# A change to a kernel

A Trainium2 kernel in raw Bass. Each change is traced through the code before it is run; then its result is given, and at the end why.

## The inputs

From the reference program:

~~~python
kernel_name = 'mk_sandwich_d2_jaxref_r8_576b14'
~~~

The reference program's inputs, by name, type and shape:

~~~text
L0_attn_x: float32 [8, 512, 128]
L0_attn_Wq: float32 [4, 128, 128]
L0_attn_bq: float32 [4, 128]
L0_attn_Wk: float32 [4, 128, 128]
L0_attn_bk: float32 [4, 128]
L0_attn_Wv: float32 [4, 128, 128]
L0_attn_bv: float32 [4, 128]
L0_attn_Wo: float32 [4, 128, 128]
L0_attn_bo: float32 [4, 128]
L0_attn_ln1_s: float32 [4, 128]
L0_attn_ln1_b: float32 [4, 128]
L0_attn_W1: float32 [4, 128, 512]
L0_attn_b1: float32 [4, 512]
L0_attn_W2: float32 [4, 512, 128]
L0_attn_b2: float32 [4, 128]
L0_attn_ln2_s: float32 [4, 128]
L0_attn_ln2_b: float32 [4, 128]
L0_ffn_ln_gamma: float32 [128]
L0_ffn_ln_beta: float32 [128]
L0_ffn_fc1_q: int32 [128, 512]
L0_ffn_fc1_scales: float32 [1, 512]
L0_ffn_fc1_bias: float32 [512]
L0_ffn_fc2_q: int32 [512, 128]
L0_ffn_fc2_scales: float32 [4, 128]
L0_ffn_fc2_bias: float32 [128]
L1_attn_W_r: float32 [128, 128]
L1_attn_W_i: float32 [128, 128]
L1_attn_lambd: float32 [128]
L1_ffn_w_gate: float32 [352, 128]
L1_ffn_w_up: float32 [352, 128]
L1_ffn_w_down: float32 [128, 352]
~~~

## The kernel

This version passes the check below. Parts that the changes do not touch are left out, as marked.

~~~python
from contextlib import ExitStack
import concourse.bass as bass
from concourse import mybir
ALU = mybir.AluOpType
ACT = mybir.ActivationFunctionType
AX = mybir.AxisListType
F32 = mybir.dt.float32
F32R = mybir.dt.float32r
I32 = mybir.dt.int32
ds = bass.ds
P = 128
NB = 8
S = 512
C = S // P
BLOCKS = 4
FF = 512
K = FF // P
INNER = 352
JW = [128, 128, 96]
QB = 16
XB = P // QB
HB = INNER // QB
EPS_IN, EPS = 1e-6, 1e-5
QSTEPS = 9
A_BQ, A_BK, A_BV, A_COLS = 384, 385, 386, 387
B_W1, B_W2 = P, P + FF
B_BO, B_S1, B_C1, B_B1, B_B2, B_S2, B_C2, B_COLS = 1152, 1153, 1154, 1155, 1159, 1160, 1161, 1162
LN_BLOCKS = NB
PAIRS = NB // 2
LN_FFN = 0
LN_SCAN = LN_FFN + 4 * PAIRS
LN_OUT = NB + 2 * NB * BLOCKS
def sandwich(nc, x, wa, wb, wri, vecs, q1, q2, s1, s2, b2, wgu, wd, out):
    with ExitStack() as ctx:
        def sb(name, shape, dt=F32):
            return ctx.enter_context(nc.sbuf_tensor(name, shape, dt))
        def sem(name):
            return ctx.enter_context(nc.semaphore(name))
        res = sb("res", [P, NB * S])
        xT = sb("xT", [P, NB * S])
        vT = sb("vT", [P, NB * S])
        rT = sb("rT", [P, NB * S])
        iT = sb("iT", [P, NB * S])
        wa_sb = sb("wa_sb", [P, A_COLS])
        wb_sb = sb("wb_sb", [P, B_COLS])
        wri_sb = sb("wri_sb", [P, 2, P])
        wriT = sb("wriT", [P, 2, P])
# ... lines 48 to 75 left out
        pmv = sb("pmv", [P, 2, 2 * C, 2])
        pve = sb("pve", [P, 2, 2 * C])
        prs = sb("prs", [P, 2, 2 * C])
        prs2 = sb("prs2", [P, 2, 2 * C])
        att = sb("att", [P, 10, S])
        eK, eQ, Q, Kf, inv = ([att[:, 2 * n + p, :] for p in range(2)] for n in range(5))
        ksum = sb("ksum", [P, 2])
        kv = sb("kv", [P, 2])
        a1 = sb("a1", [P, S])
        r1 = sb("r1", [P, S])
        n1 = sb("n1", [P, S])
        x1T = [sb(f"x1T{p}", [P, S]) for p in range(2)]
        hS = [sb(f"hS{p}", [P, S]) for p in range(2)]
        fS = sb("fS", [P, S])
        r2 = sb("r2", [P, S])
        n2 = sb("n2", [P, S])
        cp = [sb(f"cp{p}", [P, S]) for p in range(2)]
        nrm = [n1, r2]
        nrd = [x1T[0], x1T[1]]
        xn1 = [sb(f"xn1_{p}", [P, S]) for p in range(2)]
        xnb = [q1_sb[:].bitcast(F32), q2_sb[:].rearrange("p k d -> p (k d)").bitcast(F32)]
        xh = [sb(f"xh{p}", [P, S]) for p in range(2)]
        xe = [hS[0], hS[1]]
        hT = [sb(f"hT{p}", [P, S]) for p in range(2)]
        w1h, w1l = sb("w1h", [P, FF], F32R), sb("w1l", [P, FF], F32R)
        x1h = [sb(f"x1h{p}", [P, S], F32R) for p in range(2)]
        x1l = [sb(f"x1l{p}", [P, S], F32R) for p in range(2)]
        y = [att[:, K * p:K * p + K, :] for p in range(2)]
        rr = [s1_sb, s2_sb[:].rearrange("p k d -> p (k d)")]
        sg = [sb(f"sg{p}", [P, INNER]) for p in range(2)]
        inner = [[t[:, p * C * INNER:(p + 1) * C * INNER].rearrange("p (c n) -> p c n", c=C) for p in range(2)]
                 for t in (iT, rT)]
        hb, hq = inner
        hqT = [fS, a1, r1]
        nmr = sb("nmr", [P, 2, C])
        amax = sb("amax", [P, C * HB])
        scl = [sb(f"scl{p}", [P, C * HB]) for p in range(2)]
# ... lines 113 to 117 left out
        bank = [ctx.enter_context(nc.psum_tensor(f"bank{n}", [P, S], F32)) for n in range(8)]
        names = """waits_passed wa_in wb_in wri_in vec_in ffn_in fp4_in out_sent
            ident_ready const_ready zero_ready
            stats_read stats_ready var_ready rstd_ready norm_done r_turned x_turned xT_ready
            wri_turned wri_ready
            bias1_ready bias_ready k_done q_done v_done kneg_done qneg_done kexp_done qexp_done
            qround_done k_ready qkv_used log_done inv_done vT_ready
            wo_done g1_done g2_done h_done hg_done f_done fg_done sum1_done sum2_done x1_ready w1h_ready w1l_ready x1h_ready x1l_ready
            w1f_step pstats_read pstats_ready pvar_ready prstd_ready prs2_step
            x4_copied a_turned a_normed a_added xn1_ready xh_ready h_turned hT_ready silu_done z_done
# ... lines 128 to 134 left out
        def tok(ap):
            return ap.rearrange("p (c d) -> p c d", c=C)
        def row(t, b):
            return t[:, ds(b * S, S)]
        def wait(eng, name, value):
            eng.wait_ge(s[name], value)
            eng.sem_inc(s["waits_passed"], 1)
        def blocked(t, blocks):
            return t[:, 0:blocks * QB].rearrange("p (n e) -> p n e", e=QB)
        def spread(t, blocks):
            return t[:, 0:blocks].unsqueeze(2).broadcast_to([P, blocks, QB])
        block = ctx.enter_context(nc.Block())
        @block.sync
        def _(sp):
            for b in range(NB):
                sp.dma_start(tok(row(res, b)), x[b].rearrange("(c p) d -> p c d", p=P)).then_inc(x_in[b], 16)
                if b == 1:
                    sp.dma_start(wri_sb[:], wri).then_inc(s["wri_in"], 16)
                    sp.dma_start(wa_sb[:], wa[0]).then_inc(s["wa_in"], 16)
                    sp.dma_start(vec_sb[:], vecs).then_inc(s["vec_in"], 16)
            sp.dma_start(wb_sb[:], wb[0]).then_inc(s["wb_in"], 16)
            sp.dma_start(q1_sb[:], q1).then_inc(s["ffn_in"], 16)
            sp.dma_start(q2_sb[:], q2.rearrange("(k p) d -> p k d", p=P)).then_inc(s["ffn_in"], 16)
# ... lines 158 to 166 left out
            with sp.Fori(1, BLOCKS) as i:
                sp.wait_ge(s["vT_ready"], i * NB)
                sp.dma_start(wa_sb[:], wa[ds(i, 1)].rearrange("o p n -> (o p) n")).then_inc(s["wa_in"], 16)
                sp.wait_ge(s["xT_ready"], i * NB + NB)
                sp.dma_start(wb_sb[:], wb[ds(i, 1)].rearrange("o p n -> (o p) n")).then_inc(s["wb_in"], 16)
            with sp.Fori(0, NB) as b:
                sp.wait_ge(s["o_added"], b + 1)
                sp.dma_start(out[ds(b, 1)].rearrange("o (c p) d -> p (o c) d", p=P),
                             tok(row(res, b))).then_inc(s["out_sent"], 16)
            sp.wait_ge(s["out_sent"], 16 * NB)
        @block.gpsimd
        def _(pool):
# ... lines 179 to 187 left out
            def inv_std(n, slot, eps):
                wait(pool, "stats_ready", n + 1)
                pool.tensor_scalar(ve[:, slot, :], mv[:, slot, :, 1], eps, None, ALU.add).then_inc(s["var_ready"], 1)
                pool.wait_ge(s["var_ready"], n + 1)
                pool.tensor_tensor(rstd[:, slot, :], ve[:, slot, :], nhalf, ALU.pow).then_inc(s["rstd_ready"], 1)
            def inv_std2(m, g):
                wait(pool, "pstats_ready", m + 1)
                pool.tensor_scalar(pve[:, g, :], pmv[:, g, :, 1], EPS, None, ALU.add).then_inc(s["pvar_ready"], 1)
                pool.wait_ge(s["pvar_ready"], m + 1)
                pool.tensor_tensor(prs[:, g, :], pve[:, g, :], nhalf2[:], ALU.pow).then_inc(s["prstd_ready"], 1)
            def add_to_res(done, signal, src, b):
                wait(pool, done, b + 1)
                pool.tensor_tensor(row(res, b), row(res, b), src[:], ALU.add).then_inc(s[signal], 1)
            with pool.Fori(0, NB // 2) as it:
                for p in range(2):
                    inv_std(2 * it + p, p, EPS)
            pool.wait_ge(s["ffn_in"], 80)
            pool.tensor_scalar(w1f[:], q1_sb[:], -128.0, None, ALU.add).then_inc(s["w1f_step"], 1)
            pool.tensor_scalar(w2f[:], q2_sb[:], -128.0, None, ALU.add).then_inc(s["w1f_step"], 1)
            pool.wait_ge(s["w1f_step"], 2)
            pool.tensor_tensor(w1f[:], w1f[:], s1_sb[:], ALU.mult).then_inc(s["w1f_step"], 1)
            pool.tensor_tensor(w2f[:], w2f[:], s2_sb[:], ALU.mult).then_inc(s["w1f_step"], 1)
            pool.tensor_scalar(b2h[:], b2h[:], 0.5, None, ALU.mult).then_inc(s["w1f_step"], 1)
            pool.wait_ge(s["w1f_step"], 5)
            def sum1(t, b):
                wait(pool, "g2_done", t + 1)
                pool.tensor_tensor(r1[:], a1[:], row(xT, b), ALU.add).then_inc(s["sum1_done"], 1)
            def sum2(t, par):
                pool.wait_ge(s["fg_done"], t + 1)
                pool.tensor_tensor(r2[:], fS[:], x1T[par][:], ALU.add).then_inc(s["sum2_done"], 1)
            with pool.Fori(0, BLOCKS) as i:
                t0, n0 = i * NB, i * (2 * NB) + LN_BLOCKS
                w1 = wb_sb[:, B_W1:B_W1 + FF]
                wait(pool, "wb_in", i * 16 + 16)
                pool.tensor_copy(w1h[:], w1).then_inc(s["w1h_ready"], 1)
                pool.wait_ge(s["w1h_ready"], i + 1)
                pool.tensor_tensor(w1l[:], w1, w1h[:].bitcast(F32), ALU.subtract).then_inc(s["w1l_ready"], 1)
                sum1(t0, 0)
                inv_std(n0, 1, EPS_IN)
                sum1(t0 + 1, 1)
                def step(b, par, ln, prev=True, nxt=True, nxt2=True):
                    if prev:
                        sum2(t0 + b - 1, 1 - par)
                    if nxt:
                        inv_std(ln, 1, EPS_IN)
                    if nxt2:
                        sum1(t0 + b + 2, b + 2)
                    if prev:
                        inv_std(ln + int(nxt), 0, EPS_IN)
                step(0, 0, n0 + 1, prev=False)
                with pool.Fori(0, NB // 2 - 2) as j:
                    for u in range(2):
                        step(j * 2 + 1 + u, (1 + u) % 2, n0 + j * 4 + 2 + 2 * u)
                step(NB - 3, 1, n0 + 2 * NB - 6)
                step(NB - 2, 0, n0 + 2 * NB - 4, nxt2=False)
                step(NB - 1, 1, n0 + 2 * NB - 2, nxt=False, nxt2=False)
                sum2(t0 + NB - 1, 1)
                inv_std(n0 + 2 * NB - 1, 0, EPS_IN)
            def norm_of_norm(m, j):
                own = [0]
                def step(ins):
                    own[0] += 1
                    ins.then_inc(s["prs2_step"], 1)
                    wait(pool, "prs2_step", j * 5 + own[0])
                pool.wait_ge(s["prstd_ready"], m + 1)
                step(pool.tensor_tensor(prs2[:, 0, :], prs[:, 0, :], prs[:, 0, :], ALU.mult))
                step(pool.tensor_tensor(prs2[:, 0, :], prs2[:, 0, :], pmv[:, 0, :, 1], ALU.mult))
                step(pool.tensor_scalar(prs2[:, 0, :], prs2[:, 0, :], EPS, None, ALU.add))
                step(pool.tensor_tensor(prs2[:, 0, :], prs2[:, 0, :], nhalf2[:], ALU.pow))
                pool.tensor_tensor(prs2[:, 0, :], prs2[:, 0, :], prs[:, 0, :], ALU.mult).then_inc(s["prs2_step"], 1)
            def ffn_step(j, m, nxt=True, prev=True, body=True):
                if body:
                    for p in range(2):
# ... lines 261 to 263 left out
                        pool.tensor_tensor(tok(xnb[p][:]), tok(xn1[p][:]),
                                           b2h[:].unsqueeze(1).broadcast_to([P, C, P]), ALU.add)\
                            .then_inc(s["xnb_done"], 1)
                if nxt:
# ... lines 268 to 288 left out
            def minus_mean(m, jx):
                pool.wait_ge(s["prstd_ready"], m + 1)
                pool.tensor_tensor(prs2[:, 1, :], prs[:, 1, :], pmv[:, 1, :, 0], ALU.mult)\
                    .then_inc(s["prs2_step"], 1)
                wait(pool, "prs2_step", jx * 2 + (5 * PAIRS + 1))
                pool.tensor_scalar(prs2[:, 1, :], prs2[:, 1, :], -1.0, None, ALU.mult).then_inc(s["prs2_step"], 1)
            def quant_tail(q, m, t, scale, dst, blocks):
                w = blocks * QB
                pool.wait_ge(s["quant_half"], q + 1)
                pool.tensor_tensor(t[:, 0:w], t[:, 0:w], m[:, 0:w], ALU.subtract)\
                    .then_inc(s["quant_sub"], 1)
                pool.wait_ge(s["quant_sub"], q + 1)
                pool.tensor_tensor(dst, blocked(t, blocks), spread(scale, blocks), ALU.mult)\
                    .then_inc(s["quant_done"], 1)
            def scan_step(j, m, prev=True, body=True):
                if body:
                    inv_std2(m, 0)
                if prev:
                    inv_std2(m + int(body), 1)
                    minus_mean(m + int(body), j - 1)
                if body:
                    for p in range(2):
                        add_to_res("s_normed", "s_added", nrm[p], j * 2 + p)
                if prev:
                    for p in range(2):
                        quant_tail(j * 2 + (p - 2), qmx[p], qtx[p], scl[p], blocked(xh[p], C * XB), C * XB)
# ... lines 315 to 318 left out
            def out_norm(b, par):
                n = b + LN_OUT
                inv_std(n, par, EPS)
                pool.wait_ge(s["rstd_ready"], n + 1)
                pool.tensor_tensor(nmr[:, par, :], rstd[:, par, :], mv[:, par, :, 0], ALU.mult)\
                    .then_inc(s["nmr_step"], 1)
                wait(pool, "nmr_step", b * 2 + 1)
                pool.tensor_scalar(nmr[:, par, :], nmr[:, par, :], -1.0, None, ALU.mult).then_inc(s["nmr_step"], 1)
                add_to_res("o_normed", "o_added", nrm[par], b)
            def fp4_step(b, par, prev=True):
                quant_tail(b + NB, qm[par], qt[par], scl[par], hq[par].rearrange("p c (n e) -> p (c n) e", e=QB),
                           C * HB)
                if prev:
                    out_norm(b - 1, 1 - par)
            fp4_step(0, 0, prev=False)
            with pool.Fori(0, NB // 2 - 1) as j:
                for u in range(2):
                    fp4_step(j * 2 + (1 + u), 1 - u)
            fp4_step(NB - 1, 1)
            out_norm(NB - 1, 1)
        @block.scalar
        def _(act):
            act.wait_ge(s["wri_turned"], 1)
            act.activation(wriT[:].rearrange("p w d -> p (w d)"), bank[0][:, 0:2 * P], ACT.Identity)\
               .then_inc(s["wri_ready"], 1)
            with act.Fori(0, NB // 2) as it:
                for p in range(2):
                    wait(act, "x_turned", it * 2 + p + 1)
                    act.activation(row(xT, it * 2 + p), bank[6 + p][:], ACT.Identity).then_inc(s["xT_ready"], 1)
            act.wait_ge(s["const_ready"], 3)
            with act.Fori(0, BLOCKS) as i:
                t0, n0 = i * NB, i * (2 * NB) + LN_BLOCKS
                act.preload_act_table_set("natural_log_exp_and_others")
                act.wait_ge(s["bias_ready"], i + 1)
                def exps(b, par, now, late):
                    if now:
                        act.wait_ge(s["q_done"], t0 + b + 1)
                        act.activation(eQ[par], bank[2 + par][:], ACT.Relu, bias=nbias[:, 0:1], scale=-1.0)\
                           .then_inc(s["qneg_done"], 1)
                        act.wait_ge(s["k_done"], t0 + b + 1)
                        act.activation(eK[par], bank[par][:], ACT.Relu, bias=nbias[:, 1:2], scale=-1.0)\
                           .then_inc(s["kneg_done"], 1)
                        act.wait_ge(s["qneg_done"], t0 + b + 1)
                        act.activation(eQ[par], eQ[par], ACT.Exp, scale=-1.0).then_inc(s["qexp_done"], 1)
                    if late:
                        act.wait_ge(s["k_ready"], t0 + b)
                        act.activation(inv[1 - par], Q[1 - par], ACT.Ln, bias=eps_col[:],
                                       scale=ksum[:, 1 - par:2 - par]).then_inc(s["log_done"], 1)
                    if now:
                        act.wait_ge(s["kneg_done"], t0 + b + 1)
                        act.activation(eK[par], eK[par], ACT.Exp, scale=-1.0).then_inc(s["kexp_done"], 1)
                    if late:
                        act.wait_ge(s["log_done"], t0 + b)
                        act.activation(inv[1 - par], inv[1 - par], ACT.Exp, scale=-1.0)\
                           .then_inc(s["inv_done"], 1)
                exps(0, 0, True, False)
                with act.Fori(0, NB // 2 - 1) as j:
                    for u in range(2):
                        exps(j * 2 + 1 + u, (1 + u) % 2, True, True)
                exps(NB - 1, 1, True, True)
                exps(NB, 0, False, True)
                act.preload_act_table_set("gelu_apprx_tanh_and_others")
                act.wait_ge(s["wb_in"], i * 16 + 16)
                def gelu_a(b):
                    act.wait_ge(s["wo_done"], t0 + b + 1)
                    act.activation(a1[:], bank[0][:], ACT.Gelu_apprx_tanh, bias=wb_sb[:, B_BO:B_BO + 1])\
                       .then_inc(s["g1_done"], 1)
                def gelu_b(b):
                    act.wait_ge(s["g1_done"], t0 + b + 1)
                    act.activation(a1[:], a1[:], ACT.Gelu_apprx_tanh).then_inc(s["g2_done"], 1)
                def gelu_h(b, c):
                    act.wait_ge(s["h_done"], (t0 + b) * 4 + (c + 1))
                    act.activation(hS[c % 2][:], bank[1 + c % 2][:], ACT.Gelu_apprx_tanh,
                                   bias=wb_sb[:, B_B1 + c:B_B1 + c + 1]).then_inc(s["hg_done"], 1)
                def gelu_f(b):
                    act.wait_ge(s["f_done"], t0 + b + 1)
                    act.activation(fS[:], bank[3][:], ACT.Gelu_apprx_tanh, bias=wb_sb[:, B_B2:B_B2 + 1])\
                       .then_inc(s["fg_done"], 1)
                def scale1(n, par):
                    act.wait_ge(s["x_turned"], n + 1)
                    act.activation(x1T[par][:], bank[5][:], ACT.Identity, bias=wb_sb[:, B_C1:B_C1 + 1],
                                   scale=wb_sb[:, B_S1:B_S1 + 1]).then_inc(s["x1_ready"], 1)
                    act.activation(x1h[par][:], bank[5][:], ACT.Identity, bias=wb_sb[:, B_C1:B_C1 + 1],
                                   scale=wb_sb[:, B_S1:B_S1 + 1]).then_inc(s["x1h_ready"], 1)
                def scale2(n, b):
                    wait(act, "x_turned", n + 1)
                    act.activation(row(xT, b), bank[7][:], ACT.Identity, bias=wb_sb[:, B_C2:B_C2 + 1],
                                   scale=wb_sb[:, B_S2:B_S2 + 1]).then_inc(s["xT_ready"], 1)
                def step(b, par, ln, prev=True, prev2=True, nxt=True, nxt2=True):
                    if prev:
                        gelu_f(b - 1)
                    gelu_h(b, 0)
                    gelu_h(b, 1)
                    if nxt2:
                        gelu_a(b + 2)
                        gelu_b(b + 2)
                    if prev2:
                        scale2(ln - 1, b - 2)
                    gelu_h(b, 2)
                    if nxt:
                        scale1(ln, 1 - par)
                    gelu_h(b, 3)
                gelu_a(0)
                gelu_b(0)
                scale1(n0, 0)
                gelu_a(1)
                gelu_b(1)
                step(0, 0, n0 + 1, prev=False, prev2=False)
                step(1, 1, n0 + 2, prev2=False)
                with act.Fori(1, NB // 2 - 1) as j:
                    for u in range(2):
                        step(j * 2 + u, u, n0 + j * 4 + 2 * u)
                step(NB - 2, 0, n0 + 2 * NB - 4, nxt2=False)
                step(NB - 1, 1, n0 + 2 * NB - 2, nxt=False, nxt2=False)
                gelu_f(NB - 1)
                scale2(n0 + 2 * NB - 2, NB - 2)
                scale2(n0 + 2 * NB - 1, NB - 1)
            act.preload_act_table_set("silu_and_others")
            act.wait_ge(s["vec_in"], 16)
            act.wait_ge(s["xT_ready"], NB + NB * BLOCKS)
            def copy_x4(j):
                for p in range(2):
                    act.activation(cp[p][:], row(xT, j * 2 + p), ACT.Identity).then_inc(s["x4_copied"], 1)
            def scale_h(j):
                for p in range(2):
                    act.wait_ge(s["h_turned"], j * 2 + (p + 1))
                    act.activation(hT[p][:], bank[6 + p][:], ACT.Identity, bias=vec_sb[:, 1:2],
                                   scale=vec_sb[:, 0:1]).then_inc(s["hT_ready"], 1)
            def copy_xT(j):
                for p in range(2):
                    wait(act, "e_turned", j * 2 + (p + 1))
                    act.activation(row(xT, j * 2 + p), bank[6 + p][:], ACT.Identity).then_inc(s["xT_ready"], 1)
            def ffn_step(j, nxt=True, prev=True):
                if nxt:
                    copy_x4(j + 1)
                for p in range(2):
                    for k in range(K):
                        act.wait_ge(s["h_done"], j * 8 + (4 * NB * BLOCKS + 4 * p + k + 1))
                        act.activation(y[p][:, k, :], bank[k % 2][:], ACT.Silu,
                                       bias=vec_sb[:, 2 + k:3 + k]).then_inc(s["silu_done"], 1)
                if prev:
                    copy_xT(j - 1)
                if nxt:
                    scale_h(j + 1)
# ... lines 463 to 468 left out
            copy_xT(PAIRS - 1)
            act.preload_act_table_set("natural_log_exp_and_others")
            act.activation(lam[:, 0:1], vec_sb[:, 6:7], ACT.Abs).then_inc(s["lam_step"], 1)
            act.wait_ge(s["lam_step"], 1)
            act.activation(lam[:, 1:2], lam[:, 0:1], ACT.Exp, scale=-1.0).then_inc(s["lam_step"], 1)
            act.wait_ge(s["lam_step"], 2)
            act.activation(lam[:, 2:3], lam[:, 1:2], ACT.Ln, bias=1.0).then_inc(s["lam_step"], 1)
            act.preload_act_table_set("exp_and_others")
            act.wait_ge(s["lamx_step"], 9)
            def gate(b):
                for g, t in enumerate((rT, iT)):
                    wait(act, "ri_done", b * 2 + (g + 1))
                    act.activation(row(t, b), bank[2 * (b % 2) + g][:], ACT.Tanh, scale=0.5)\
                       .then_inc(s["gates_done"], 1)
            def decay(b):
                act.wait_ge(s["gates_done"], 2 * b + 2)
                act.activation(row(vT, b), row(rT, b), ACT.Exp, bias=lam[:, 6:7], scale=lam[:, 6:7])\
                   .then_inc(s["decay_done"], 1)
                act.activation(row(rT, b), row(rT, b), ACT.Exp, bias=lam[:, 7:8], scale=lam[:, 7:8])\
                   .then_inc(s["decay_done"], 1)
            for b in range(NB + 1):
                if b < NB:
                    gate(b)
                if b:
                    decay(b - 1)
            act.preload_act_table_set("sqrt_and_others")
            for b in range(NB):
                act.wait_ge(s["e2_done"], b + 1)
                act.activation(row(rT, b), row(rT, b), ACT.Sqrt, bias=quarter[:], scale=-0.25)\
                   .then_inc(s["root_done"], 1)
            act.preload_act_table_set("silu_and_others")
            act.wait_ge(s["wq_turned"], 1)
            for n in range(2):
# ... lines 502 to 505 left out
            def scan_step(j):
                wait(act, "prs2_step", j * 2 + 5 * PAIRS)
                for p in range(2):
                    for c in range(C):
                        k = p * C + c
                        last = act.activation(xn1[p][:, c * P:(c + 1) * P],
                                              res[:, ds(j * 2 * S + ((p - 2) * S + c * P), P)],
                                              ACT.Identity, bias=prs2[:, 1, k:k + 1], scale=prs[:, 1, k:k + 1])
                    last.then_inc(s["x_normed"], 1)
                for p in range(2):
                    wait(act, "x_turned2", j * 2 + (p - 1))
                    act.activation(row(xT, j * 2 + (p - 2)), bank[6 + p][:], ACT.Identity).then_inc(s["xq_ready"], 1)
            with act.Fori(1, PAIRS + 1) as j:
                scan_step(j)
            def copy_x(b, par):
                act.activation(hT[par][:], row(xT, b), ACT.Identity).then_inc(s["xh_copied"], 1)
            def gate_silu(b, cs):
                for c in cs:
                    act.wait_ge(s["g_done"], b * C + (c + 1))
                    act.activation(sg[c % 2][:], bank[c % 2][:, 0:INNER], ACT.Silu).then_inc(s["sg_done"], 1)
            def copy_h(b, par):
                for i in range(3):
                    act.wait_ge(s["t_turned"], b * 3 + (i + 1))
                    act.activation(hqT[i][0:JW[i], :], bank[4 + (par + i) % 2][0:JW[i], :], ACT.Identity)\
                       .then_inc(s["t_ready"], 1)
            def out_norm(b, par):
                wait(act, "nmr_step", b * 2 + 2)
                for c in range(C):
                    last = act.activation(nrm[par][:, c * P:(c + 1) * P], bank[6 + par][:, c * P:(c + 1) * P],
                                          ACT.Identity, bias=nmr[:, par, c:c + 1], scale=rstd[:, par, c:c + 1])
                last.then_inc(s["o_normed"], 1)
            def fp4_step(b, par, prev=True, prev2=True, nxt=True, nxt2=True):
                if nxt2:
                    copy_x(b + 2, par)
                if nxt:
                    gate_silu(b + 1, (2, 3))
                if prev:
                    copy_h(b - 1, 1 - par)
                if prev2:
                    out_norm(b - 2, par)
                if nxt2:
                    gate_silu(b + 2, (0, 1))
# ... lines 548 to 553 left out
            fp4_step(1, 1, prev2=False)
            with act.Fori(1, NB // 2 - 1) as j:
                for u in range(2):
                    fp4_step(j * 2 + u, u)
            fp4_step(NB - 2, 0, nxt2=False)
            fp4_step(NB - 1, 1, nxt=False, nxt2=False)
            fp4_step(NB, 0, nxt=False, nxt2=False)
            out_norm(NB - 1, 1)
        @block.tensor
        def _(pe):
            def turn(dst, src, signal):
                for c in range(C):
                    last = pe.transpose(dst[:, c * P:(c + 1) * P], src[:, c * P:(c + 1) * P], ident[:])
                last.then_inc(signal, 1)
            pe.wait_ge(s["ident_ready"], 2)
            pe.wait_ge(s["wri_in"], 16)
            pe.transpose(bank[0][:, 0:P], wri_sb[:, 0, :], ident[:])
            pe.transpose(bank[0][:, P:2 * P], wri_sb[:, 1, :], ident[:]).then_inc(s["wri_turned"], 1)
            with pe.Fori(0, NB // 2) as it:
                for p in range(2):
                    pe.wait_ge(s["norm_done"], it * 2 + p + 1)
                    turn(bank[6 + p], xh[p], s["x_turned"])
            with pe.Fori(0, BLOCKS) as i:
                t0, n0 = i * NB, i * (2 * NB) + LN_BLOCKS
                pe.wait_ge(s["xT_ready"], t0 + NB)
                wait(pe, "wa_in", i * 16 + 16)
                def kqv(b, par):
                    pe.wait_ge(s["qkv_used"], t0 + b + 1)
                    xin = row(xT, b)
                    pe.matmul(bank[2 + par][:], wa_sb[:, 0:P], xin, start=True, stop=True).then_inc(s["q_done"], 1)
                    pe.matmul(bank[par][:], wa_sb[:, P:2 * P], xin, start=True, stop=True).then_inc(s["k_done"], 1)
                    pe.matmul(bank[4 + par][:], wa_sb[:, 2 * P:3 * P], xin, start=True, stop=True)\
                      .then_inc(s["v_done"], 1)
                with pe.Fori(0, NB // 2) as j:
                    for u in range(2):
                        kqv(j * 2 + u, u)
                pe.wait_ge(s["vT_ready"], t0 + NB)
                pe.wait_ge(s["wb_in"], i * 16 + 16)
                wait(pe, "w1l_ready", i + 1)
                def wo(b):
                    pe.matmul(bank[0][:], wb_sb[:, 0:P], row(vT, b), start=True, stop=True).then_inc(s["wo_done"], 1)
                def in1(t):
                    pe.wait_ge(s["sum1_done"], t + 1)
                    turn(bank[4], r1, s["r_turned"])
                def out1(n):
                    pe.wait_ge(s["norm_done"], n + 1)
                    turn(bank[5], n1, s["x_turned"])
                def in2(t):
                    pe.wait_ge(s["sum2_done"], t + 1)
                    turn(bank[6], r2, s["r_turned"])
                def out2(n):
                    pe.wait_ge(s["norm_done"], n + 1)
                    turn(bank[7], n2, s["x_turned"])
                def up(b, par, c):
                    if c == 0:
                        pe.wait_ge(s["x1l_ready"], t0 + b + 1)
                    hi, lo = (w[:, c * P:(c + 1) * P] for w in (w1h, w1l))
                    pe.matmul(bank[1 + c % 2][:], hi, x1h[par][:], start=True, stop=False)
                    pe.matmul(bank[1 + c % 2][:], hi, x1l[par][:], start=False, stop=False)
                    pe.matmul(bank[1 + c % 2][:], lo, x1h[par][:], start=False, stop=True).then_inc(s["h_done"], 1)
                def down(b, c, prev):
                    if c == 0 and prev:
                        pe.wait_ge(s["fg_done"], t0 + b)
                    pe.wait_ge(s["hg_done"], (t0 + b) * 4 + (c + 1))
                    mm = pe.matmul(bank[3][:], wb_sb[:, B_W2 + c * P:B_W2 + (c + 1) * P], hS[c % 2][:],
                                   start=(c == 0), stop=(c == K - 1))
                    if c == K - 1:
                        mm.then_inc(s["f_done"], 1)
                def step(b, par, ln, prev=True, prev2=True, nxt=True, nxt2=True):
                    if nxt:
                        in1(t0 + b + 1)
                    up(b, par, 0)
                    up(b, par, 1)
                    if nxt2:
                        wo(b + 2)
                    down(b, 0, prev)
                    if prev2:
                        out2(ln - 1)
                    if prev:
                        in2(t0 + b - 1)
                    up(b, par, 2)
                    if nxt:
                        out1(ln)
                    down(b, 1, prev)
                    up(b, par, 3)
                    down(b, 2, prev)
                    down(b, 3, prev)
                wo(0)
                in1(t0)
                wo(1)
                out1(n0)
                step(0, 0, n0 + 1, prev=False, prev2=False)
                step(1, 1, n0 + 2, prev2=False)
                with pe.Fori(1, NB // 2 - 1) as j:
                    for u in range(2):
                        step(j * 2 + u, u, n0 + j * 4 + 2 * u)
                step(NB - 2, 0, n0 + 2 * NB - 4, nxt2=False)
                step(NB - 1, 1, n0 + 2 * NB - 2, nxt=False, nxt2=False)
                out2(n0 + 2 * NB - 2)
                in2(t0 + NB - 1)
                wait(pe, "xT_ready", t0 + 2 * NB - 1)
                out2(n0 + 2 * NB - 1)
            pe.wait_ge(s["xT_ready"], NB + NB * BLOCKS)
            pe.wait_ge(s["w1f_step"], 5)
            def in_a(j):
                for p in range(2):
                    pe.wait_ge(s["x4_copied"], j * 2 + (p + 1))
                    turn(bank[4 + p], cp[p], s["a_turned"])
            def out_h(j):
                for p in range(2):
                    pe.wait_ge(s["xh_ready"], j * 2 + (p + 1))
                    turn(bank[6 + p], xh[p], s["h_turned"])
            def out_e(j):
                for p in range(2):
                    pe.wait_ge(s["e_normed"], j * 2 + (p + 1))
                    turn(bank[6 + p], xe[p], s["e_turned"])
            def ffn_step(j, nxt=True, prev=True):
                if nxt:
# ... lines 672 to 690 left out
                if nxt:
                    if prev:
                        wait(pe, "xT_ready", j * 2 + (NB + NB * BLOCKS))
                    out_h(j + 1)
            in_a(0)
# ... lines 696 to 699 left out
            ffn_step(PAIRS - 1, nxt=False)
            pe.wait_ge(s["xT_ready"], NB * BLOCKS + 2 * NB - 2)
            out_e(PAIRS - 1)
            pe.wait_ge(s["wri_ready"], 1)
            for b in range(NB):
                pe.wait_ge(s["xT_ready"], NB + NB * BLOCKS + b + 1)
                for g in range(2):
                    if b >= 2:
                        pe.wait_ge(s["gates_done"], 2 * (b - 2) + g + 1)
                    pe.matmul(bank[2 * (b % 2) + g][:], wriT[:, g, :], row(xT, b), start=True, stop=True)\
                      .then_inc(s["ri_done"], 1)
            pe.wait_ge(s["gates_done"], 2 * NB)
# ... lines 712 to 718 left out
            def in_s(j, prev=True):
                for p in range(2):
                    pe.wait_ge(s["scan_done"], j * 2 + (p + 1))
                    if prev:
                        pe.wait_ge(s["s_normed"], j * 2 + (p - 1))
                    turn(bank[4 + p], cp[p], s["s_turned"])
            def in_x(j):
                for p in range(2):
                    pe.wait_ge(s["quant_done"], j * 2 + (p + 1))
                    turn(bank[6 + p], xh[p], s["x_turned2"])
            in_s(0, prev=False)
            in_s(1)
# ... lines 731 to 735 left out
            def gates(b, par, cs, first=False):
                if 0 in cs:
                    pe.wait_ge(s["xh_copied"], b + 1)
                for c in cs:
                    if not first or c >= 2:
                        pe.wait_ge(s["hb_done"], b * C + (c - 1))
                    for g in range(2):
                        mm = pe.matmul(bank[2 * g + c % 2][:, 0:INNER], hT[par][:, c * P:(c + 1) * P],
                                       wguT[:, g, :], start=True, stop=True)
                    mm.then_inc(s["g_done"], 1)
# ... lines 746 to 760 left out
            def fp4_step(b, par, prev=True, nxt=True, nxt2=True):
                if nxt:
                    gates(b + 1, 1 - par, (2, 3))
                if prev:
                    out(b - 1, 1 - par)
                if nxt2:
                    gates(b + 2, par, (0, 1))
# ... lines 768 to 780 left out
        def _(dve):
            for n in range(2):
                dve.memset(credit[:, n:n + 1], 0.0).then_inc(s["qkv_used"], 1)
            def stats(n, slot, src):
                for c in range(C):
                    last = dve.bn_stats(st[:, slot, c, :], src[:, c * P:(c + 1) * P])
                last.then_inc(s["stats_read"], 1)
                wait(dve, "stats_read", n + 1)
                for c in range(C):
                    last = dve.bn_aggr(mv[:, slot, c, :], st[:, slot, c, :])
                last.then_inc(s["stats_ready"], 1)
            def norm(n, slot, src, dst):
                dve.wait_ge(s["rstd_ready"], n + 1)
                for c in range(C):
                    last = dve.tensor_scalar(dst[:, c * P:(c + 1) * P], src[:, c * P:(c + 1) * P],
                                             mv[:, slot, c, 0:1], rstd[:, slot, c:c + 1], ALU.subtract, ALU.mult)
                last.then_inc(s["norm_done"], 1)
            def stats2(m, g, srcs, ready):
                for p in range(2):
                    if ready:
                        ready(p)
                    for c in range(C):
                        last = dve.bn_stats(pst[:, g, p * C + c, :], srcs[p][:, c * P:(c + 1) * P])
                last.then_inc(s["pstats_read"], 1)
                wait(dve, "pstats_read", m + 1)
                for k in range(2 * C):
                    last = dve.bn_aggr(pmv[:, g, k, :], pst[:, g, k, :])
                last.then_inc(s["pstats_ready"], 1)
            def norm2(g, srcs, dsts, signal, scale=prs):
                for p in range(2):
                    for c in range(C):
                        k = p * C + c
                        last = dve.tensor_scalar(dsts[p][:, c * P:(c + 1) * P], srcs[p][:, c * P:(c + 1) * P],
                                                 pmv[:, g, k, 0:1], scale[:, g, k:k + 1], ALU.subtract, ALU.mult)
                    last.then_inc(s[signal], 1)
            def quant(g, t, src, blocks, free=None, between=None, qm=qm, qt=qt, count="quant_step", per=QSTEPS - 2):
                w = blocks * QB
                step = [0]
                def own(ins):
                    step[0] += 1
                    ins.then_inc(s[count], 1)
                    dve.wait_ge(s[count], g * per + step[0])
# ... lines 823 to 834 left out
                assert step[0] == QSTEPS - 2
                return dve.tensor_tensor(qt[t][:, 0:w], qx[:, 0:w], qm[t][:, 0:w], ALU.add)
            def quant_weights(g, dst, src, blocks):
                w = blocks * QB
                quant(g, 0, src, blocks, count="wquant_step", per=QSTEPS).then_inc(s["wquant_step"], 1)
                dve.wait_ge(s["wquant_step"], g * QSTEPS + QSTEPS - 1)
                dve.tensor_tensor(qx[:, 0:w], qt[0][:, 0:w], qm[0][:, 0:w], ALU.subtract).then_inc(s["wq_sub"], 1)
                dve.wait_ge(s["wq_sub"], g + 1)
                dve.tensor_tensor(dst, blocked(qx, blocks), spread(scl[0], blocks), ALU.mult)\
                   .then_inc(s["wquant_step"], 1)
            def first_norms(it, later):
                for p in range(2):
                    dve.wait_ge(x_in[it * 2 + p], 16)
                    stats(it * 2 + p, p, row(res, it * 2 + p))
                for p in range(2):
                    if later:
                        dve.wait_ge(s["xT_ready"], it * 2 + (p - 1))
                    norm(it * 2 + p, p, row(res, it * 2 + p), xh[p])
            for it in range(NB // 2):
                first_norms(it, it > 0)
            with dve.Fori(0, BLOCKS) as i:
                t0, n0 = i * NB, i * (2 * NB) + LN_BLOCKS
                dve.wait_ge(s["wa_in"], i * 16 + 16)
                dve.tensor_scalar(bias1[:], wa_sb[:, A_BQ:A_BK + 1], 1.0, None, ALU.add).then_inc(s["bias1_ready"], 1)
                dve.tensor_scalar(nbias[:], wa_sb[:, A_BQ:A_BK + 1], -1.0, None, ALU.mult).then_inc(s["bias_ready"], 1)
                dve.wait_ge(s["bias_ready"], i + 1)
                def attend(b, par, now, late):
                    if now:
                        dve.wait_ge(s["qexp_done"], t0 + b + 1)
                        dve.tensor_scalar(eQ[par], eQ[par], -1.0, 1.0, ALU.add, ALU.add)\
                           .then_inc(s["qround_done"], 1)
                        dve.wait_ge(s["qround_done"], t0 + b + 1)
# ... lines 867 to 874 left out
                        dve.scalar_tensor_tensor(out=Kf[par], in0=bank[4 + par][:], scalar=wa_sb[:, A_BV:A_BV + 1],
                                                 in1=Kf[par], op0=ALU.add, op1=ALU.mult,
                                                 accum_out=kv[:, par:par + 1]).then_inc(s["qkv_used"], 1)
                    if late:
                        dve.wait_ge(s["inv_done"], t0 + b)
                        dve.wait_ge(s["qkv_used"], t0 + b + 2)
                        dve.scalar_tensor_tensor(out=row(vT, b - 1), in0=Q[1 - par], scalar=kv[:, 1 - par:2 - par],
                                                 in1=inv[1 - par], op0=ALU.mult, op1=ALU.mult)\
                           .then_inc(s["vT_ready"], 1)
                attend(0, 0, True, False)
                with dve.Fori(0, NB // 2 - 1) as j:
# ... lines 886 to 889 left out
                def turned(n):
                    dve.wait_ge(s["r_turned"], n + (1 - LN_BLOCKS))
                def rest(r, par):
                    dve.wait_ge(s["x1h_ready"], t0 + r + 1)
                    dve.tensor_tensor(x1l[par][:], x1T[par][:], x1h[par][:].bitcast(F32), ALU.subtract)\
                       .then_inc(s["x1l_ready"], 1)
                def first(n, r):
                    turned(n)
                    stats(n, 1, bank[4])
                    norm(n, 1, bank[4], n1)
                    rest(r, r)
                def both(n, r, par, prev=True):
                    turned(n)
                    stats(n, 1, bank[4])
                    if prev:
                        norm(n - 1, 0, bank[6], n2)
                    norm(n, 1, bank[4], n1)
                    turned(n + 1)
                    stats(n + 1, 0, bank[6])
                    rest(r, par)
                def second(n):
                    turned(n)
                    stats(n, 0, bank[6])
                    norm(n, 0, bank[6], n2)
# ... lines 914 to 923 left out
            def rows(j):
                return [row(res, j * 2 + p) for p in range(2)]
            def ffn_step(j, m, nxt=True, prev=True):
                if prev:
                    for p in range(2):
                        dve.wait_ge(s["z_done"], j * 2 + (p - 1))
                        dve.wait_ge(s["xnb_done"], j * 2 + (p - 1))
                        dve.scalar_tensor_tensor(out=rr[p][:], in0=bank[2 + p][:], scalar=0.5, in1=xnb[p][:],
                                                 op0=ALU.mult, op1=ALU.add).then_inc(s["rr_done"], 1)
                if nxt:
                    stats2(m, 0, bank[4:6], lambda p: dve.wait_ge(s["a_turned"], j * 2 + (p + 3)))
# ... lines 935 to 968 left out
            def lx(ins):
                done[0] += 1
                ins.then_inc(s["lamx_step"], 1)
                dve.wait_ge(s["lamx_step"], done[0])
# ... lines 973 to 983 left out
            for b in range(NB):
                dve.wait_ge(s["gates_done"], 2 * b + 2)
                dve.scalar_tensor_tensor(out=row(iT, b), in0=row(iT, b), scalar=1.0, in1=row(xT, b),
                                         op0=ALU.add, op1=ALU.mult).then_inc(s["ix_done"], 1)
                if b:
                    dve.wait_ge(s["decay_done"], 2 * b)
                    dve.tensor_scalar(row(rT, b - 1), row(rT, b - 1), 1.0, None, ALU.min).then_inc(s["e2_done"], 1)
            dve.wait_ge(s["decay_done"], 2 * NB)
            dve.tensor_scalar(row(rT, NB - 1), row(rT, NB - 1), 1.0, None, ALU.min).then_inc(s["e2_done"], 1)
            dve.wait_ge(s["fp4_in"], 80)
            quant_weights(0, wguq[:].rearrange("p j (n e) -> p (j n) e", e=QB),
# ... lines 995 to 997 left out
            def scan(j):
                for p in range(2):
                    b = j * 2 + p
                    dve.wait_ge(s["root_done"], b + 1)
                    dve.tensor_tensor(row(rT, b), row(rT, b), row(iT, b), ALU.mult).then_inc(s["drive_done"], 1)
                for p in range(2):
                    b = j * 2 + p
                    dve.wait_ge(s["drive_done"], b + 1)
                    dve.tensor_tensor_scan(cp[p][:], row(vT, b), row(rT, b), 0.0, ALU.mult, ALU.add)\
                       .then_inc(s["scan_done"], 1)
            def quant_rows(q, p, src, blocks, free=None, **to):
                quant(q, p, src, blocks, free, **to).then_inc(s["quant_half"], 1)
# ... lines 1010 to 1030 left out
            def gated(b, par, cs):
                for c in cs:
                    dve.wait_ge(s["sg_done"], b * C + (c + 1))
                    dve.tensor_tensor(hb[par][:, c, :], bank[2 + c % 2][:, 0:INNER], sg[c % 2][:], ALU.mult)\
                       .then_inc(s["hb_done"], 1)
            def out_stats(b, par):
                wait(dve, "o_done", b + 1)
                stats(b + LN_OUT, par, bank[6 + par])
            def fp4_step(b, par, prev=True, nxt=True):
                if nxt:
                    gated(b + 1, 1 - par, (0, 1))
                dve.wait_ge(s["hb_done"], b * C + C)
                quant_rows(b + NB, par, hb[par].rearrange("p c (n e) -> p (c n) e", e=QB), C * HB,
                           free=lambda: dve.wait_ge(s["quant_done"], b + (NB - 1)),
                           between=(lambda: gated(b + 1, 1 - par, (2, 3))) if nxt else None)
                if prev:
                    out_stats(b - 1, 1 - par)
# ... lines 1048 to 1054 left out
def kernel(**inputs):
# ... lines 1056 to 1082 left out
    for name, v in arrays.items():
        v = np.ascontiguousarray(v)
        feeds[f"in_{name}"] = v
        args.append(nc.dram_tensor(f"in_{name}", v.shape, mybir.dt.from_np(v.dtype), kind="ExternalInput").ap())
    args.append(nc.dram_tensor("out_x", (NB, S, P), F32, kind="ExternalOutput").ap())
# ... lines 1088 to 1090 left out
~~~

## The check

Each version is built for the chip and then run in the instruction-level simulator with its race detector on. The run must end, and the outputs must be finite and agree with the reference within bounds. A version can fail by a data race, a semaphore race, a deadlock, NaN or inf, wrong values, a read of memory that it has not written, or a refusal by the build. The simulator fills memory that was never written with NaN and refuses most reads of bytes that still belong to an earlier tile.

## Change 1, to the kernel above

~~~diff
--- before.py
+++ after.py
@@ -223,8 +223,8 @@
                 pool.wait_ge(s["w1h_ready"], i + 1)
                 pool.tensor_tensor(w1l[:], w1, w1h[:].bitcast(F32), ALU.subtract).then_inc(s["w1l_ready"], 1)
                 sum1(t0, 0)
+                sum1(t0 + 1, 1)
                 inv_std(n0, 1, EPS_IN)
-                sum1(t0 + 1, 1)
                 def step(b, par, ln, prev=True, nxt=True, nxt2=True):
                     if prev:
                         sum2(t0 + b - 1, 1 - par)
@@ -346,9 +346,9 @@
                     wait(act, "x_turned", it * 2 + p + 1)
                     act.activation(row(xT, it * 2 + p), bank[6 + p][:], ACT.Identity).then_inc(s["xT_ready"], 1)
             act.wait_ge(s["const_ready"], 3)
+            act.preload_act_table_set("natural_log_exp_and_others")
             with act.Fori(0, BLOCKS) as i:
                 t0, n0 = i * NB, i * (2 * NB) + LN_BLOCKS
-                act.preload_act_table_set("natural_log_exp_and_others")
                 act.wait_ge(s["bias_ready"], i + 1)
                 def exps(b, par, now, late):
                     if now:
@@ -420,9 +420,9 @@
                     gelu_h(b, 3)
                 gelu_a(0)
                 gelu_b(0)
-                scale1(n0, 0)
                 gelu_a(1)
                 gelu_b(1)
+                scale1(n0, 0)
                 step(0, 0, n0 + 1, prev=False, prev2=False)
                 step(1, 1, n0 + 2, prev2=False)
                 with act.Fori(1, NB // 2 - 1) as j:
@@ -431,6 +431,7 @@
                 step(NB - 2, 0, n0 + 2 * NB - 4, nxt2=False)
                 step(NB - 1, 1, n0 + 2 * NB - 2, nxt=False, nxt2=False)
                 gelu_f(NB - 1)
+                act.preload_act_table_set("natural_log_exp_and_others")
                 scale2(n0 + 2 * NB - 2, NB - 2)
                 scale2(n0 + 2 * NB - 1, NB - 1)
             act.preload_act_table_set("silu_and_others")
@@ -569,16 +570,17 @@
             pe.wait_ge(s["wri_in"], 16)
             pe.transpose(bank[0][:, 0:P], wri_sb[:, 0, :], ident[:])
             pe.transpose(bank[0][:, P:2 * P], wri_sb[:, 1, :], ident[:]).then_inc(s["wri_turned"], 1)
+            pe.wait_ge(s["wri_ready"], 1)
             with pe.Fori(0, NB // 2) as it:
                 for p in range(2):
                     pe.wait_ge(s["norm_done"], it * 2 + p + 1)
                     turn(bank[6 + p], xh[p], s["x_turned"])
             with pe.Fori(0, BLOCKS) as i:
                 t0, n0 = i * NB, i * (2 * NB) + LN_BLOCKS
-                pe.wait_ge(s["xT_ready"], t0 + NB)
                 wait(pe, "wa_in", i * 16 + 16)
                 def kqv(b, par):
-                    pe.wait_ge(s["qkv_used"], t0 + b + 1)
+                    wait(pe, "qkv_used", t0 + b + 1)
+                    pe.wait_ge(s["xT_ready"], t0 + b + 1)
                     xin = row(xT, b)
                     pe.matmul(bank[2 + par][:], wa_sb[:, 0:P], xin, start=True, stop=True).then_inc(s["q_done"], 1)
                     pe.matmul(bank[par][:], wa_sb[:, P:2 * P], xin, start=True, stop=True).then_inc(s["k_done"], 1)
@@ -587,7 +589,8 @@
                 with pe.Fori(0, NB // 2) as j:
                     for u in range(2):
                         kqv(j * 2 + u, u)
-                pe.wait_ge(s["vT_ready"], t0 + NB)
+                wait(pe, "qkv_used", t0 + NB + 1)
+                wait(pe, "vT_ready", t0 + 2)
                 pe.wait_ge(s["wb_in"], i * 16 + 16)
                 wait(pe, "w1l_ready", i + 1)
                 def wo(b):
@@ -639,8 +642,9 @@
                     down(b, 2, prev)
                     down(b, 3, prev)
                 wo(0)
+                wait(pe, "g1_done", t0 + 1)
+                wo(1)
                 in1(t0)
-                wo(1)
                 out1(n0)
                 step(0, 0, n0 + 1, prev=False, prev2=False)
                 step(1, 1, n0 + 2, prev2=False)
~~~

### Trace

1. Hunks in order.
   - Pool: `sum1(t0 + 1, 1)` now precedes `inv_std(n0, 1, EPS_IN)` (buffers r1, a1, xT).
   - Act: the "natural_log_exp_and_others" preload moves ahead of the loop.
   - Act: `scale1(n0, 0)` now follows `gelu_a(1)`, `gelu_b(1)` (a1, bank 0, bank 5).
   - Act: the same preload is added before the two final `scale2` calls.
   - PE: a wait on wri_ready is added. The block-wide xT_ready wait becomes a wait per b, and the qkv_used wait goes through `wait`.
   - PE: vT_ready t0+NB becomes qkv_used t0+NB+1 plus vT_ready t0+2.
   - PE: `wo(1)` goes before `in1(t0)`, behind g1_done t0+1.

2. Pool order, i=0, t0=0. `sum1(0)` waits g2_done>=1, reads a1 and writes r1. `sum1(1)` waits g2_done>=2 and writes r1 again. PE's `in1(0)` waits sum1_done>=1, then `turn(bank[4], r1, ...)` reads r1 in four transposes and raises r_turned. Does anything hold `sum1(1)` until r_turned reaches 1? Formerly `inv_std(n0)` stood between and waited stats_ready n0+1. DVE raises that only after `turned(n)` saw r_turned and `stats` had read bank 4. That chain is now behind `sum1(1)`, so the only remaining gate is g2_done>=2.

3. What does g2_done>=2 imply? It comes from `gelu_b(1)`, after g1_done>=2 from `gelu_a(1)`, after wo_done>=2 from `wo(1)`. On PE, `wo(1)` precedes `in1(0)`, so its completion says nothing about the transposes that follow. Act no longer passes `scale1(n0, 0)`, whose wait `x_turned, n + 1` implied `out1(n0)` and hence `in1(0)`. Pool's second write of r1 and PE's read of r1 are therefore unordered. Suspicion confirmed.

4. The a1 buffer. `gelu_b(0)` raises g2_done to 1, then Pool's `sum1(0)` reads a1. Act's next instruction is `gelu_a(1)`, which writes a1 after waiting wo_done>=2. PE issues `wo(1)` once g1_done>=1, which `gelu_a(0)` already raised. No wait on sum1_done lies on this path, whereas the old `scale1(n0, 0)` carried one through x_turned, norm_done and r_turned. Act's write of a1 is unordered with Pool's read: a second hazard, met even earlier. The independent engines synchronise only through semaphores, as the Trainium skill's architecture overview states.

5. Do later trips of the block share this? In `step`, `sum1(t0 + b + 2)` still follows `inv_std(ln)`, and Act's `gelu_a(b + 2)` follows the previous step's `scale1`. For `step(0)`, `gelu_a(2)` follows `scale1(n0)` only, but `wo(2)` follows `in1(t0 + 1)`, which waits sum1_done t0+2, so a1 has been read. The fault is confined to the prologue, once in each of four blocks.

6. Per-row xT wait. For i=0, row b needs xT_ready b+1. For i=1, t0=8, and row 0 is the ninth increment, t0+b+1=9. The final row needs 16. The values match. PE already waited t0+2*NB-1 near the end of the preceding block, and `gelu_f(NB-1)` and every `scale1` precede that `scale2` on Act.

7. Bank 0 at the start: the new wri_ready wait puts `kqv(0)` after Act's copy of bank 0. This closes.

8. vT replacement. Two credits plus uses: qkv_used t0+NB+1=9 for i=0 means seven uses, b=0..6. b=6 held banks 0, 2, 4, so `wo` in bank 0 and `in1` in bank 4 are clear of it. b=7 held 1, 3, 5; `up` waits x1l_ready and `out1` waits norm_done, both raised by DVE after its attend trips. `wo(0)` and `wo(1)` need two vT rows, which vT_ready t0+2 gives. Part of attend is left out, so its interior is not judged. `wo(1)` overwrites bank 0 after g1_done t0+1, when `gelu_a(0)` has read it.

9. Tables: Identity serves `scale2` under the moved preload, since the skill's ScalarE page says cheap functions such as identity appear in every set. Relu, Exp and Ln then run under the natural-log set.

10. Is there a cycle? `wo(0)`, `gelu_a(0)`, `wo(1)` and `gelu_b(1)` proceed without `in1`. `sum1(0)` frees `in1(0)`, then stats, `inv_std(n0)`, norm, `out1`, `scale1`. No loop appears.

11. Weighing: the a1 write against Pool's read comes first, then the r1 write against PE's transposes. Neither depends on the data, and no printed wait closes either. Stale or mixed values could follow, but the race detector should report first. Forecast: a data race.

Verdict before the run: it fails with a data race (chance of passing: 3 in 100).

### Result

The version failed with a data race.

~~~text
RaceCondition: Single-core race (core 0)
WRITE(a1) without proper synchronization with prior op READ(a1) which is Pool instruction #39, but this WRITE is only synchronized with Pool instructions through #38.
Prior Instruction I-185 :  PL TensorTensor out=[dt.float32@r1_set:[[512, 128], [1, 512]]] in=[dt.float32@a1_set:[[512, 128], [1, 512]], dt.float32@xT_set:[[4096, 128], [1, 512]]] op=AluOpType.add  update:S[sum1_done]++1
Current Instruction I-914 : ACT Activation wait:S[wo_done]>=R[Activation_tmp_911] out=[dt.float32@a1_set:[[512, 128], [1, 512]]] in=[dt.float32@bank0_set:[[512, 128], [1, 512]], dt.float32@wb_sb_set+1152:[[1162, 128], [1, 1]], 1, 0] func=ActivationFunctionType.Gelu_apprx_tanh  update:S[g1_done]++1
~~~

## Trying a fix

Step 4 found this: the WRITE(a1), I-914 waiting on wo_done, is `gelu_a(1)`; the unsynchronised READ(a1), Pool #39, is `sum1(t0, 0)`. With `a1` and `r1` kept as single buffers, a repair must supply sum1_done t0+1 there, and r_turned before `sum1(t0 + 1, 1)` for step 3's r1 race; waits keep the new orders.

~~~diff
--- before.py
+++ after.py
@@ -224,4 +224,5 @@
                 pool.tensor_tensor(w1l[:], w1, w1h[:].bitcast(F32), ALU.subtract).then_inc(s["w1l_ready"], 1)
                 sum1(t0, 0)
+                wait(pool, "r_turned", n0 + (1 - LN_BLOCKS))
                 sum1(t0 + 1, 1)
                 inv_std(n0, 1, EPS_IN)
@@ -421,4 +422,5 @@
                 gelu_a(0)
                 gelu_b(0)
+                wait(act, "sum1_done", t0 + 1)
                 gelu_a(1)
                 gelu_b(1)
~~~

Act now rewrites a1 only after Pool has read it, and Pool rewrites r1 only after the first transposes of the block; with 16 turns per block, the target 16*i+1 counts exactly those. `wo(1)` needs only g1_done t0+1, so `in1(t0)` is still reached and no cycle forms. The remaining risk is a hidden race at the loosened waits of xT_ready or vT_ready, where parts of attend are left out. A pass is likely. Chance of passing: 87 in 100.

The patched version passed the check.

The run confirms that both waits let the version end with outputs in bounds; the patched version was not run on a chip. It is a cure. The two overlaps that it removes, Act's `gelu_a(1)` beside Pool's first `sum1`, and Pool's second `sum1` beside the transposes of `in1(t0)`, are the two faults themselves. The new orders stay. The `r_turned` wait was not tested alone, so its need rests on the code. The check reports no other fault.

## Why change 1 failed

The rule is that a single buffer may be rewritten only when the write is ordered after its previous reader, directly or through a chain of waits; a wait on the producer of the new data supplies that only where the producer is itself ordered after that reader. Before the change `in1(t0)`, which waits `sum1_done`, stood before `wo(1)`, and `scale1(n0, 0)` stood before `gelu_a(1)`. A chip could be harmed too: the Trainium skill's architecture overview says engines run in parallel and unsynchronised access to the same memory is a real hazard.

The trace in hindsight. The forecast was right. Step 4 decided it; it credits only the old `scale1(n0, 0)` and omits the second former guard, `in1(t0)` ahead of `wo(1)`. Step 5 has a weak reason: the previous step's `scale1` covers row b, while `a1` last held row b+1; `in1(t0 + b + 1)` before `wo(b + 2)` closes every step, as it says for step 0.

The `r1` hazard of steps 2 and 3 was not reported. The wait on `sum1_done` alone would leave it open, and the patched version closes it with the wait on `r_turned`. Its pass supports steps 6 to 8 and 10 in the simulator; step 8 leaves `attend` unjudged because lines are left out.

To carry over. When code is reordered so that later work starts earlier, check for each reused buffer whether its next write is still ordered after the previous reader's semaphore, here `sum1_done`, either by its own wait or through the waits of the instructions that it follows.
